# A change to a kernel

A Trainium2 kernel in Tile for eight cores. Each change is traced through the code before it is run; then its result is given, and at the end why.

## The inputs

From the reference program:

~~~python
kernel_name = 'mk_decoder_postln_d1_seqx_r4_80c8ec'
~~~

The reference program's inputs, by name, type and shape, before any split over the cores:

~~~text
x: bfloat16 [2, 512, 1024]
ctx_4096: bfloat16 [2, 1024, 1024]
L0_attn_Wq: bfloat16 [1024, 32, 32]
L0_attn_bq: bfloat16 [32, 32]
L0_attn_Wk: bfloat16 [1024, 32, 8]
L0_attn_bk: bfloat16 [32, 8]
L0_attn_Wv: bfloat16 [1024, 32, 8]
L0_attn_bv: bfloat16 [32, 8]
L0_xattn_x1_scale: bfloat16 [1]
L0_xattn_x1_zp: bfloat16 [1]
L0_xattn_x2_scale: bfloat16 [1]
L0_xattn_x2_zp: bfloat16 [1]
L0_ffn_gate_w: bfloat16 [1024, 8]
L0_ffn_up_w: bfloat16 [1024, 2048]
L0_ffn_down_w: bfloat16 [2048, 1024]
L0_ffn_fc1_w: bfloat16 [1024, 512]
L0_ffn_fc2_w: bfloat16 [512, 1024]
L0_ffn_expert_w: bfloat16 [512, 512]
L0_ffn_ln_gamma: bfloat16 [1024]
L0_ffn_ln_beta: bfloat16 [1024]
~~~

## The kernel

This version passes the check below.

~~~python
import concourse.bass as bass
import concourse.tile as tile
from concourse import mybir
from concourse.libnrt import PhysicalAddress, get_dma_mask_from_physical, logical_to_physical_core_id
from concourse.masks import make_identity
BF = mybir.dt.bfloat16
F32 = mybir.dt.float32
F16 = mybir.dt.float16
ACT = mybir.ActivationFunctionType
ALU = mybir.AluOpType
AX = mybir.AxisListType
EPS = 1e-5
QD = 64
def input_shard_spec():
    return {
        "x": ("core_a", ("core_b", "hbm"), None),
        "ctx_4096": ("core_a", ("core_b", "hbm"), None),
        "L0_attn_Wq": (("core_b", "hbm"), None, None),
        "L0_ffn_expert_w": (("core_b", "hbm"), None),
    }
def chip(arm):
    rank = arm.logical % 8
    phys = [logical_to_physical_core_id(arm.logical - rank + r, arm.node_id_4, trn_type="TRN2") for r in range(8)]
    return rank, arm.pa.phys, phys
def send(cc, arm, dst, src, sem, done):
    rank, me, phys = chip(arm)
    mask = get_dma_mask_from_physical(me, me)
    dsts = [bass.Dst(dst, write_sem=sem.sem)]
    for r in (rank ^ 2, rank ^ 3, rank ^ 1):
        pa = PhysicalAddress.from_phys(phys[r])
        assert get_dma_mask_from_physical(me, phys[r]) == mask
        dsts.append(bass.Dst(dst, rid=pa.rid, pnc=pa.pnc, write_sem=sem.sem))
    cc.remote_dma_fused([bass.RemoteDMATransfer(dma_engine_mask=mask, srcs=[src], dsts=dsts)], local_sem=done)
    return bin(mask).count("1")
def kernel(tc: tile.TileContext, ins: dict, outs: list) -> None:
    nc = tc.nc
    pid = nc.partition_id()
    with (
        nc.allow_low_precision("bf16 activations"),
        tc.sbuf_pool(name="w", bufs=1) as wp,
        tc.sbuf_pool(name="p", bufs=2) as pp,
        tc.psum_pool(name="ps", bufs=1) as ps,
    ):
        gath = wp.tile([128, 8, 2, 512], BF, name="gath")
        wqs = [wp.tile([128, 8, QD], BF, name="wqs%d" % i) for i in range(4)]
        c16 = [wp.tile([128, 4, 1026], F16, name="c16_%d" % i) for i in range(2)]
        em = wp.tile([128, 4, 1024], BF, name="emall")
        behind = wp.tile([128, 1], BF, name="behind")
        order = (1, 2, 3, 4, 5, 6, 7)
        halves = {1: (12, 13), 2: (14, 17), 3: (2, 3), 4: (4, 7)}
        o_d = outs[0].rearrange("b s n -> (b s) n")
        with tc.collective(replica_groups=[list(range(8))], shared_outs=[gath[:]] + [t[:] for t in wqs + c16 + [em]], sems=18) as cc:
            with tc.manual_schedule():
                fin = body(tc, nc, cc, ins, wp, pp, ps, wqs, c16, em)
            for arm in tc.SwitchCoreId([mybir.EngineType.Pool], n=256):
                rank, me, phys = chip(arm)
                cc.wait_inc(cc.sems[9], 16, block_collective=True)
                def put(to, slot, src, sem):
                    pa = PhysicalAddress.from_phys(phys[to])
                    mask = get_dma_mask_from_physical(me, phys[to])
                    cc.remote_dma(slot, src, remote_sem=cc.sems[sem], pid=pa.pnc, routing_id=pa.rid, dma_engine_mask=mask)
                def got(frm, slot, sem):
                    n = bin(get_dma_mask_from_physical(phys[frm], me)).count("1")
                    cc.wait_inc(cc.sems[sem], n, acquire=[slot])
                whole = {5: 5, 6: 15, 7: 6}
                if rank == 0:
                    for r in order:
                        if r in halves:
                            for h in (1, 0):
                                got(r, gath[:, r, h, :], halves[r][1 - h])
                        else:
                            got(5 if r == 7 else r, gath[:, r, :, :], whole[r])
                elif rank in halves:
                    for h in (0, 1) if rank == 3 else (1, 0):
                        put(0, gath[:, rank, h, :], fin[:, h], halves[rank][1 - h])
                elif rank == 7:
                    put(5, gath[:, 7, :, :], fin, 6)
                else:
                    if rank == 5:
                        nc.gpsimd.tensor_copy(behind[:], fin[:, 0, 0:1])
                    put(0, gath[:, rank, :, :], fin, whole[rank])
                    if rank == 5:
                        got(7, gath[:, 7, :, :], 6)
                        put(0, gath[:, 7, :, :], gath[:, 7, :, :], 6)
        with tc.If(pid == 0):
            gath16 = gath[:].rearrange("p r h n -> p (r h) n")
            for j, step, n in ((1, 1, 1), (0, 1, 1), (3, 1, 1), (2, 3, 2), (4, 5, 2), (6, 1, 1), (8, 1, 1), (10, 1, 2), (7, 1, 1), (12, 1, 2), (14, 1, 2)):
                r, h = j // 2, j % 2
                stride = ((j + step) // 2 - r) * 128 * 1024 + ((j + step) % 2 - h) * 512
                to = bass.AP(tensor=o_d.tensor, offset=o_d.offset + r * 128 * 1024 + h * 512, ap=[[1024, 128], [stride, n], [1, 512]])
                src = gath16[:, j:j + step * (n - 1) + 1:step, :] if r else fin[:, h:h + 1, :]
                nc.sync.dma_start(out=to, in_=src)
def body(tc, nc, cc, ins, wp, pp, ps, wqs, c16, em_all):
    pe, dve, act, pool, sp = nc.tensor, nc.vector, nc.scalar, nc.gpsimd, nc.sync
    def W(shape, dt, name):
        return wp.tile(shape, dt, name=name)
    def small(n, name, dt=F32):
        return wp.tile([128, n], dt, name=name)
    def bank(tag, shape=(128, 512), dt=F32, name=None):
        return ps.tile(list(shape), dt, name=name or "ps_" + tag, tag=tag, bufs={"A": 2, "S": 2, "M": 2}.get(tag, 1))
    xs = W([128, 1024], BF, "xs")
    wq = W([128, 2, 1024], BF, "wq")
    wq_mine = [W([128, 2, QD], BF, "wq_mine%d" % i) for i in range(4)]
    wk = W([128, 8, 256], BF, "wk")
    wv = W([128, 8, 256], BF, "wv")
    cx = W([128, 2, 1024], BF, "cx")
    cq = W([128, 2, 1026], F16, "cq")
    fc1 = W([128, 8, 512], BF, "fc1")
    gate = W([128, 8, 8], BF, "gate")
    up = W([128, 8, 2048], BF, "up")
    ew = W([128, 512], BF, "ew")
    down = W([128, 16, 1024], BF, "down")
    fc2 = W([128, 4, 1024], BF, "fc2")
    rows = W([128, 1536], BF, "rows")
    sc = W([128, 4], BF, "sc")
    warm = W([128, 128], BF, "warm")
    ident = W([128, 128], BF, "ident")
    make_identity(nc, ident[:])
    dve.memset(warm[:], 0.0)
    row0 = W([128, 128], BF, "row0")
    dve.memset(row0[:], 0.0)
    dve.memset(row0[0:1, :], 1.0)
    row4 = W([128, 128], BF, "row4")
    dve.memset(row4[:], 0.0)
    dve.memset(row4[0:4, :], 1.0)
    dve.memset(sc[:], 0.0)
    dve.memset(rows[:, 0:1536], 0.0)
    ident16 = W([128, 128], F16, "ident16")
    ones = W([128, 128], BF, "ones")
    pool.memset(ones[:], 1.0)
    eps = W([128, 1], F32, "eps")
    dve.memset(eps[:], EPS)
    dve.tensor_copy(ident16[:], ident[:])
    act.preload_act_table_set("natural_log_exp_and_others")
    for i, n in enumerate(("L0_xattn_x1_scale", "L0_xattn_x1_zp", "L0_xattn_x2_scale", "L0_xattn_x2_zp")):
        (act if i < 2 else pool).dma_start(out=sc[0:1, i:i + 1], in_=ins[n].rearrange("(o n) -> o n", o=1))
    def row(name, at, n):
        src = ins[name]
        src = src.rearrange("(o d) h -> o (d h)", o=1) if len(src.shape) == 2 else src.rearrange("(o n) -> o n", o=1)
        sp.dma_start(out=rows[0:1, at:at + n], in_=src)
    kt = lambda w: w.rearrange("(k p) n -> p k n", p=128)
    kv = lambda w: w.rearrange("(k p) d g -> p k (d g)", p=128)
    wq_f = wq[:].rearrange("p a n -> p (a n)")
    wqp = [wq_f[:, 2 * a:2 * b].rearrange("p (a n) -> p a n", a=2) for a, b in ((0, 512), (512, 768), (768, 1024))]
    w4 = [w.rearrange("p a (c r) -> p a c r", r=4) for w in wqp]
    def wq_load(i):
        a = (0, 512, 768)[i]
        sp.dma_start(out=wqp[i], in_=kv(ins["L0_attn_Wq"])[:, :, a:a + (512, 256, 256)[i]])
    wq_load(0)
    wq_load(1)
    sp.dma_start(out=xs[:], in_=ins["x"][0])
    def wk_load(lo, hi):
        sp.dma_start(out=wk[:, lo:hi, :], in_=kv(ins["L0_attn_Wk"])[:, lo:hi, :])
    wk_load(0, 4)
    wk_load(4, 6)
    row("L0_attn_bk", 1024, 256)
    bq_d = ins["L0_attn_bq"].rearrange("d h -> (d h)")
    sp.dma_start(out=rows[0:4, 0:1021], in_=bass.AP(tensor=bq_d.tensor, offset=bq_d.offset, ap=[[1, 4], [1, 1021]]))
    wk_load(6, 8)
    row("L0_attn_bv", 1280, 256)
    junk = bank("A", name="junk")
    for _ in range(20):
        pe.matmul(junk[:, 0:128], lhsT=warm[:], rhs=warm[:], start=True, stop=True)
    def wq_sum(i):
        n = 128 if i else 64
        t = bank("AS"[i < 2], (128, 128), name="wsum")
        for r in range(4):
            rhs = w4[i][:, :, :, r] if i else w4[i][:, 1, :, r]
            pe.matmul(t[:], lhsT=ident[:], rhs=rhs, start=(r == 0), stop=(r == 3))
        if i:
            act.copy(wq_mine[i + 1][:].rearrange("p a n -> p (a n)"), t[:])
        else:
            for j in range(2):
                act.copy(wq_mine[j][:, 1, :], t[:, QD * j:QD * j + QD])
                dve.tensor_reduce(wq_mine[j][:, 0, :], w4[0][:, 0, QD * j:QD * j + QD, :], axis=AX.X, op=ALU.add)
    wq_sem = (12, 13, 14, 17)
    def wq_send(parts, then=None):
        for arm in tc.SwitchCoreId([mybir.EngineType.Pool], n=256):
            rank = arm.logical % 8
            for i in parts:
                n = send(cc, arm, wqs[i][:, 2 * (rank % 4):2 * (rank % 4) + 2, :], wq_mine[i][:], cc.sems[wq_sem[i]], cc.sems[9])
                cc.wait_inc(cc.sems[9], n, acquire_for_writing=[wq_mine[i][:]])
            if then:
                then()
        for i in parts:
            cc.wait_inc(cc.sems[wq_sem[i]], 64, acquire=[wqs[i][:]])
    wq_sum(0)
    wq_sum(1)
    xr = small(256, "xr")
    xs4 = xs[:].rearrange("p (c r) -> p c r", r=4)
    wq_send((0,), lambda: pool.memset(wq_f[0:1, 1536:1537], 0.0))
    pool.tensor_tensor(out=xr[:, 128:256], in0=xs4[:, 128:256, 0], in1=xs4[:, 128:256, 1], op=ALU.add)
    wq_send((1, 2))
    wq_load(2)
    sp.dma_start(out=ew[:], in_=ins["L0_ffn_expert_w"][:, :])
    sp.dma_start(out=wv[:], in_=kv(ins["L0_attn_Wv"]))
    def filler(n, tile_):
        for _ in range(n):
            pe.matmul(tile_, lhsT=warm[:], rhs=warm[:], start=True, stop=True)
    filler(3, junk[:, 0:128])
    xT = W([128, 8, 128], BF, "t_x")
    for c, b in enumerate("TVMM"):
        tp = bank(b, (128, 2, 128), BF, "tp_x")
        for k in range(2):
            pe.transpose(tp[:, k, :], xs[:, 256 * c + 128 * k:256 * c + 128 * k + 128], ident[:])
        (act.copy if c % 2 else dve.tensor_copy)(xT[:, 2 * c:2 * c + 2, :], tp[:])
    dve.tensor_reduce(xr[:, 0:128], xs4[:, 0:128, :], axis=AX.X, op=ALU.add)
    for r in (2, 3):
        pool.tensor_tensor(out=xr[:, 128:256], in0=xr[:, 128:256], in1=xs4[:, 128:256, r], op=ALU.add)
    for i in range(2):
        sp.dma_start(out=cx[:, i, :], in_=kt(ins["ctx_4096"][0])[:, i, :])
    up_d = kt(ins["L0_ffn_up_w"])
    k_sb = W([128, 32, 8], BF, "k_sb")
    q_sb = W([128, 32, 8], BF, "q_sb")
    v_sb = W([128, 8, 32], BF, "v_sb")
    bq4 = rows[:, 0:1024].rearrange("p (c r) -> p r c", r=4)[:, 0, :]
    def bias(ts, b, start):
        for t, n, m in ts:
            pe.matmul(t[:], lhsT=row0[:], rhs=rows[:, b + n:b + m], start=start, stop=False)
    def kv_proj(ts, w, ks, start=True):
        for k in ks:
            for t, n, m in ts:
                pe.matmul(t[:], lhsT=xT[:, k, :], rhs=w[:, k, n:m], start=(start and k == 0), stop=(k == 7))
    def q_proj(tag, i):
        c = slice(QD * i, QD * i + QD)
        t = bank(tag, (128, QD), name="q_ps")
        pe.matmul(t[:], lhsT=row4[:], rhs=bq4[:, c], start=True, stop=False)
        for k in range(8):
            pe.matmul(t[:], lhsT=xT[:, k, :], rhs=wqs[i][:, k, :], start=False, stop=(k == 7))
        act.copy(q_sb[:].rearrange("p d g -> p (d g)")[:, c], t[:])
    kp = [(bank("A", (128, 160), name="k_ps"), 0, 160), (bank("T", (128, 96), name="k_ps"), 160, 256)]
    kv_proj(kp, wk, range(4))
    scp = bank("V", (128, 4), name="scp")
    pe.matmul(scp[:], lhsT=row0[:], rhs=sc[:], start=True, stop=True)
    scf = small(4, "scf")
    dve.tensor_copy(scf[:], scp[:])
    rs = small(4, "rs")
    dve.reciprocal(rs[:], scf[:])
    offs = small(4, "offs")
    dve.tensor_scalar(out=offs[:], in0=scf[:], scalar1=1024.0, scalar2=None, op0=ALU.add)
    kv_proj(kp, wk, (4, 5))
    bias(kp, 1024, False)
    kv_proj(kp, wk, (6, 7))
    for (t, n, m), copy in zip(kp, (dve.tensor_copy, act.copy)):
        copy(k_sb[:].rearrange("p e g -> p (e g)")[:, n:m], t[:])
    q_proj("A", 0)
    q_proj("S", 1)
    q_proj("S", 2)
    y1 = [bank("M", name="y1") for _ in range(2)]
    for h in range(2):
        pe.matmul(y1[h][:], lhsT=ident[:], rhs=xs[:, 512 * h:512 * h + 512], start=True, stop=True)
    wq_sum(2)
    vp = [(bank("A", (128, 256), name="v_ps"), 0, 256)]
    bias(vp, 1280, True)
    ewT = wq[:, 0, 0:512].rearrange("p (m k) -> p m k", m=4)
    ewp = bank("V", (128, 4, 128), BF, "ewp")
    for m in range(4):
        pe.transpose(ewp[:, m, :], ew[:, 128 * m:128 * m + 128], ident[:])
    act.copy(ewT, ewp[:])
    noff = small(1, "noff")
    act.activation(noff[:], offs[:, 1:2], ACT.Copy, scale=-1.0)
    noff2 = small(1, "noff2")
    act.activation(noff2[:], offs[:, 3:4], ACT.Copy, scale=-1.0)
    lnrs = small(1, "lnrs")
    act.activation(lnrs[:], rs[:, 0:1], ACT.Ln)
    s1 = small(5, "s1")
    s2 = small(5, "s2")
    DV = GV = 6
    p1s, ss, p2s, avs = {}, {}, {}, {}
    def P1(q, dv=DV):
        p1s[q] = p1 = pp.tile([128, 8, 32, 8], BF, name="p1", tag="p1", bufs=3)
        for eng, lo, hi in ((dve, 0, dv), (pool, dv, 8)):
            n = hi - lo
            eng.tensor_tensor(
                out=p1[:, lo:hi],
                in0=q_sb[:, 8 * q + lo:8 * q + hi, None, :].broadcast_to([128, n, 32, 8]),
                in1=k_sb[:, None, :, :].broadcast_to([128, n, 32, 8]),
                op=ALU.mult,
            )
    def S(q, mid=None):
        ss[q] = s = bank("S", (128, 8, 32), name="s")
        for g in range(8):
            if g == 4 and mid:
                mid()
            pe.matmul(s[:].rearrange("p d e -> p (d e)"), lhsT=ident[:], rhs=p1s[q][:, :, :, g].rearrange("p d e -> p (d e)"), start=(g == 0), stop=(g == 7))
    nms = {}
    def NM(q):
        nms[q] = nm = pp.tile([128, 8], BF, name="nm", tag="nm")
        dve.tensor_reduce(nm[:], ss[q][:], axis=AX.X, op=ALU.max, negate=True)
    def MX(q):
        s = ss[q]
        pe.matmul(s[:], lhsT=ident[:], rhs=nms[q][:, :, None].broadcast_to([128, 8, 32]), start=False, stop=True, skip_group_check=True)
    def EX(q):
        p2s[q] = p2 = pp.tile([128, 9, 8, 32], BF, name="p2", tag="p2", bufs=3)
        act.activation(p2[:, 8], ss[q][:], ACT.Exp, scale=float(1.0 / 32 ** 0.5))
    def P2(q, parts=1):
        p2 = p2s[q]
        w = 32 // parts
        for c in range(parts):
            es = slice(w * c, w * c + w)
            for eng, lo, hi in ((pool, GV, 8), (dve, 0, GV)):
                n = hi - lo
                eng.tensor_tensor(
                    out=p2[:, lo:hi, :, es],
                    in0=p2[:, 8:9, :, es].broadcast_to([128, n, 8, w]),
                    in1=v_sb[:, lo:hi, None, es].broadcast_to([128, n, 8, w]),
                    op=ALU.mult,
                )
    def AV(q, mid=None, at=12):
        avs[q] = av = bank("VT"[q % 2], (128, 8, 9), name="av")
        for e in range(32):
            if e == at and mid:
                mid()
            pe.matmul(av[:], lhsT=ident[:], rhs=p2s[q][:, :, :, e].rearrange("p g d -> p d g"), start=(e == 0), stop=(e == 31))
    ats = {}
    sa = small(4, "sa")
    def AT1(q):
        av = avs[q]
        rc = pp.tile([128, 8], F32, name="rc", tag="rc")
        dve.reciprocal(rc[:], av[:, :, 8])
        ats[q] = at = pp.tile([128, 8, 8], BF, name="at", tag="at")
        dve.scalar_tensor_tensor(
            out=at[:], in0=av[:, :, 0:8], scalar=1.0, in1=rc[:, :, None].broadcast_to([128, 8, 8]),
            op0=ALU.mult, op1=ALU.mult, accum_out=sa[:, q:q + 1],
        )
    def MO(q):
        at = ats[q]
        atf = at[:].rearrange("p d g -> p (d g)")
        wt = pp.tile([128, 64], F32, name="wt", tag="wt")
        dve.scalar_tensor_tensor(out=wt[:], in0=xr[:, 64 * q:64 * q + 64], scalar=0.5, in1=atf, op0=ALU.mult, op1=ALU.add)
        dve.scalar_tensor_tensor(out=s1[:, q + 1:q + 2], in0=sa[:, q:q + 1], scalar=4 / 1024.0, in1=s1[:, q:q + 1], op0=ALU.mult, op1=ALU.add)
        wj = pp.tile([128, 64], F32, name="wj", tag="wj")
        dve.tensor_tensor_reduce(
            out=wj[:], in0=atf, in1=wt[:], scale=4 / 1024.0, scalar=s2[:, q:q + 1],
            op0=ALU.mult, op1=ALU.add, accum_out=s2[:, q + 1:q + 2],
        )
    def AT2(q):
        at = ats[q]
        h, c = q // 2, 256 * (q % 2)
        pe.matmul(
            y1[h][:, c:c + 256], lhsT=ident[:],
            rhs=at[:].rearrange("p d g -> p (d g)")[:, :, None].broadcast_to([128, 64, 4]),
            start=False, stop=True, skip_group_check=True,
        )
    csum = small(2, "csum")
    def CC(k):
        dve.tensor_scalar(out=cx[:, k, :], in0=cx[:, k, :], scalar1=lo[:], scalar2=hi[:], op0=ALU.max, op1=ALU.min)
    def CA(k):
        act.activation(cq[:, k, 0:1024], cx[:, k, :], ACT.Identity, bias=offs[:, 3:4], scale=rs[:, 2:3], accum_out=csum[:, k:k + 1])
        act.activation(cq[:, k, 1024:1025], csum[:, k:k + 1], ACT.Identity, bias=noff2[:], scale=1.0 / 1024)
    def CS(k, then):
        for arm in tc.SwitchCoreId([mybir.EngineType.Pool], n=256):
            n = send(cc, arm, c16[k][:, arm.logical % 4, :], cq[:, k, :], cc.sems[10 + k], cc.sems[9])
            then()
            cc.wait_inc(cc.sems[9], n, acquire_for_writing=[cq[:, k, :]])
        cc.wait_inc(cc.sems[10 + k], 64, acquire=[c16[k][:]])
    def mx(q):
        if q not in nms:
            NM(q)
        MX(q)
        EX(q)
    P1(0, 7)
    wq_send((3,), lambda: pool.memset(fc2[0:1, 0, 0:1], 0.0))
    sp.dma_start(out=fc2[:], in_=kt(ins["L0_ffn_fc2_w"]))
    bet = W([128, 1024], BF, "bet")
    sp.dma_start(out=bet[:], in_=ins["L0_ffn_ln_beta"][:].partition_broadcast(128))
    P1(1)
    lo = small(1, "lo")
    dve.scalar_tensor_tensor(out=lo[:], in0=scf[:, 3:4], scalar=-1.0, in1=scf[:, 2:3], op0=ALU.mult, op1=ALU.mult)
    S(0)
    P1(2)
    hi = small(1, "hi")
    dve.scalar_tensor_tensor(out=hi[:], in0=scf[:, 2:3], scalar=255.0, in1=lo[:], op0=ALU.mult, op1=ALU.add)
    kv_proj(vp, wv, range(8), False)
    act.copy(v_sb[:], vp[0][0][:].rearrange("p (e g) -> p g e", g=8))
    mx(0)
    q_proj("A", 3)
    CC(0)
    CC(1)
    dve.memset(cq[:, :, 1025:1026], 1.0)
    S(1)
    P2(0)
    CA(0)
    CS(0, lambda: pool.memset(fc1[0:1, 0, 0:1], 0.0))
    sp.dma_start(out=fc1[:], in_=kt(ins["L0_ffn_fc1_w"]))
    sp.dma_start(out=gate[:], in_=kt(ins["L0_ffn_gate_w"]))
    def mid():
        mx(1)
    S(2, mid=mid)
    P1(3)
    NM(2)
    AV(0)
    P2(1)
    CA(1)
    mx(2)
    sq = wk[:, 0:4, :].rearrange("p a b -> p (a b)")
    act.activation(sq[:, 0:256], xr[:], ACT.Copy, scale=1 / 1024.0, accum_out=s1[:, 0:1])
    sx = small(1, "sx")
    act.activation(sq, xs[:], ACT.Square, scale=1 / 32.0, accum_out=sx[:])
    act.activation(s2[:, 0:1], sx[:], ACT.Identity, bias=eps[:])
    AT1(0)
    S(3)
    CS(1, lambda: pool.memset(up[0:1, 0, 0:1], 0.0))
    for c in range(4):
        sp.dma_start(out=up[:, :, 512 * c:512 * c + 512], in_=up_d[:, :, 512 * c:512 * c + 512])
    gam = W([128, 1024], BF, "gam")
    sp.dma_start(out=gam[:], in_=ins["L0_ffn_ln_gamma"][:].partition_broadcast(128))
    P2(2)
    AV(1, mid=lambda: mx(3), at=26)
    AT2(0)
    s12 = small(1, "s12")
    dve.tensor_tensor(out=s12[:], in0=scf[:, 0:1], in1=scf[:, 2:3], op=ALU.mult)
    ns12 = small(1, "ns12")
    dve.tensor_scalar(out=ns12[:], in0=s12[:], scalar1=-1.0, scalar2=None, op0=ALU.mult)
    MO(0)
    ns12z = small(1, "ns12z")
    dve.tensor_tensor(out=ns12z[:], in0=ns12[:], in1=offs[:, 3:4], op=ALU.mult)
    AT1(1)
    P2(3, 2)
    AV(2, mid=lambda: AT2(1), at=20)
    y01 = W([128, 512], F32, "y01")
    act.copy(y01[:], y1[0][:])
    AT1(2)
    MO(1)
    MO(2)
    AV(3, mid=lambda: AT2(2), at=26)
    AT1(3)
    MO(3)
    emp = [bank("A", name="emp") for _ in range(2)]
    def em_mm(h, ms):
        for m in ms:
            pe.matmul(emp[h][:], lhsT=ewT[:, m, :], rhs=fc2[:, m, 512 * h:512 * h + 512], start=(m == 0), stop=(m == 3))
    em_mm(0, range(3))
    AT2(3)
    em_mm(0, (3,))
    em_mm(1, range(4))
    junk = bank("V", name="junk2")
    filler(6, junk[:, 0:128])
    def ln_rstd(var, bias, name):
        l = small(1, name + "_l")
        act.activation(l[:], var, ACT.Ln, bias=bias)
        r = small(1, name + "_r")
        act.activation(r[:], l[:], ACT.Exp, scale=-0.5)
        return r
    mean1 = s1[:, 4:5]
    mm = small(1, "mm")
    act.activation(mm[:], sa[:, 3:4], ACT.Square, bias=s1[:, 3:4], scale=4 / 1024.0)
    l1 = small(1, "l1")
    act.activation(l1[:], mm[:], ACT.Ln, bias=s2[:, 4:5], scale=-1.0)
    qa = small(1, "qa")
    act.activation(qa[:], l1[:], ACT.Exp, scale=-0.5, bias=lnrs[:])
    qb = small(1, "qb")
    dve.scalar_tensor_tensor(out=qb[:], in0=mean1, scalar=qa[:], in1=offs[:, 1:2], op0=ALU.mult, op1=ALU.subtract, reverse1=True)
    q1 = W([128, 1024], F16, "q1")
    def qclamp(cs):
        z = q1[:, cs]
        dve.tensor_scalar(out=z, in0=z, scalar1=1024.0, scalar2=1279.0, op0=ALU.max, op1=ALU.min)
    qt = [slice(256 * c, 256 * c + 256) for c in range(4)]
    q1T = W([128, 8, 128], F16, "q1T")
    qtp = [bank(t, (128, 2, 128), F16, "tp_q1") for t in "SVST"]
    def qtr(c):
        for j in range(2):
            pe.transpose(qtp[c][:, j, :], q1[:, 256 * c + 128 * j:256 * c + 128 * j + 128], ident16[:])
    def qevac(c):
        to, frm = q1T[:, 2 * c:2 * c + 2, :], qtp[c][:]
        if c % 2:
            dve.tensor_scalar(out=to, in0=frm, scalar1=offs[:, 1:2], scalar2=None, op0=ALU.subtract)
        else:
            act.activation(to, frm, ACT.Identity, bias=noff[:])
    for c in (2, 3):
        act.activation(q1[:, qt[c]], y1[1][:, 256 * c - 512:256 * c - 256], ACT.Identity, bias=qb[:], scale=qa[:])
    for c, eng in ((0, dve), (1, pool)):
        eng.tensor_scalar(out=q1[:, qt[c]], in0=y01[:, qt[c]], scalar1=qa[:], scalar2=qb[:], op0=ALU.mult, op1=ALU.add)
    for c in range(4):
        qclamp(qt[c])
        qtr(c)
    for c in range(4):
        qevac(c)
    em_mine = wq[:, 1, :]
    for h in range(2):
        act.copy(em_mine[:, 512 * h:512 * h + 512], emp[h][:])
    for arm in tc.SwitchCoreId([mybir.EngineType.Pool], n=256):
        send(cc, arm, em_all[:, arm.logical % 4, :], em_mine, cc.sems[16], cc.sems[9])
        pool.memset(down[0:1, 0, 0:1], 0.0)
        pool.memset(down[0:1, 0, 512:513], 0.0)
    cc.wait_inc(cc.sems[16], 64, acquire=[em_all[:]])
    dn_d = kt(ins["L0_ffn_down_w"])
    for c in range(2):
        sp.dma_start(out=down[:, 8 * c:8 * c + 8, 0:512], in_=dn_d[:, 8 * c:8 * c + 8, 0:512])
    for n in (512, 768):
        sp.dma_start(out=down[:, :, n:n + 256], in_=dn_d[:, :, n:n + 256])
    x1n = fc2[:, 2, :]
    xa = small(1, "xa")
    dve.tensor_tensor(out=xa[:], in0=qa[:], in1=scf[:, 0:1], op=ALU.mult)
    xo = small(1, "xo")
    dve.tensor_scalar(out=xo[:], in0=mean1, scalar1=xa[:], scalar2=-1.0, op0=ALU.mult, op1=ALU.mult)
    o = [bank("S", name="o0"), bank("S", (128, 256), name="o1"), bank("A", (128, 256), name="o2")]
    ocols = [slice(0, 512), slice(512, 768), slice(768, 1024)]
    x2 = wk[:, 0:4, :].rearrange("p a b -> p (a b)")
    x2T = W([128, 8, 128], BF, "x2T")
    def xmm(i, ks):
        for k in ks:
            pe.matmul(o[i][:], lhsT=q1T[:, k, :], rhs=c16[k % 2][:, k // 2, ocols[i]], start=(k == 0), stop=(k == 7))
    def xout(i):
        dve.scalar_tensor_tensor(out=x2[:, ocols[i]], in0=o[i][:], scalar=s12[:], in1=x1n[:, ocols[i]], op0=ALU.mult, op1=ALU.add)
    om = bank("V", (128, 2), name="om")
    tps = [bank(t, (128, 4, 128), BF, "tp_x2") for t in "TV"]
    def tpx(ks):
        for k in ks:
            pe.transpose(tps[k // 4][:, k % 4, :], x2[:, 128 * k:128 * k + 128], ident[:])
    def tevac(eng, a, b):
        t = tps[a // 4][:, a % 4:a % 4 + b - a, :]
        (act.copy if eng is act else dve.tensor_copy)(x2T[:, a:b, :], t)
    xmm(0, range(2))
    for k in range(8):
        pe.matmul(om[:], lhsT=q1T[:, k, :], rhs=c16[k % 2][:, k // 2, 1024:1026], start=(k == 0), stop=(k == 7))
    xmm(0, range(2, 8))
    xmm(1, range(8))
    xp = small(1, "xp")
    dve.tensor_scalar(out=xp[:], in0=om[:, 0:1], scalar1=ns12[:], scalar2=xo[:], op0=ALU.mult, op1=ALU.add)
    xq = small(1, "xq")
    dve.scalar_tensor_tensor(out=xq[:], in0=om[:, 1:2], scalar=ns12z[:], in1=xp[:], op0=ALU.mult, op1=ALU.add)
    act.activation(x1n[:, 0:512], y1[0][:], ACT.Identity, bias=xq[:], scale=xa[:])
    dve.tensor_scalar(out=x1n[:, 512:1024], in0=y1[1][:], scalar1=xa[:], scalar2=xq[:], op0=ALU.mult, op1=ALU.add)
    st2 = W([128, 2, 6], F32, "st2")
    lat = bank("A", (128, 4, 128), name="lat")
    def fc1_mm(ks):
        for m in range(4):
            for k in ks:
                pe.matmul(
                    lat[:, m, :], lhsT=fc1[:, k, 128 * m:128 * m + 128], rhs=x2T[:, k, :],
                    start=(m == 0 and k == 0), stop=(k == 7), skip_group_check=True,
                )
    xout(0)
    tpx(range(4))
    tevac(act, 0, 4)
    xmm(2, range(8))
    xout(1)
    tpx((4, 5))
    tevac(act, 4, 6)
    fc1_mm(range(4))
    xout(2)
    tpx((6, 7))
    tevac(dve, 6, 8)
    fc1_mm((4, 5))
    fc1_mm((6, 7))
    for h in range(2):
        dve.bn_stats(st2[:, h, :], x2[:, 512 * h:512 * h + 512])
    mv2 = small(2, "mv2")
    dve.bn_aggr(mv2[:], st2[:].rearrange("p a b -> p (a b)"))
    ve2 = small(1, "ve2")
    dve.tensor_scalar(out=ve2[:], in0=mv2[:, 1:2], scalar1=EPS, scalar2=None, op0=ALU.add)
    eps3 = small(1, "eps3")
    dve.tensor_scalar(out=eps3[:], in0=ve2[:], scalar1=ve2[:], scalar2=EPS, op0=ALU.mult, op1=ALU.mult)
    lg = bank("T", (128, 8), name="lg")
    for k in range(8):
        pe.matmul(lg[:], lhsT=x2T[:, k, :], rhs=gate[:, k, :], start=(k == 0), stop=(k == 7))
    rstd2 = ln_rstd(ve2[:], 0.0, "ln2")
    top = small(8, "top")
    dve.max(top[:], lg[:])
    rw = small(1, "rw")
    dve.tensor_tensor(out=rw[:], in0=top[:, 0:1], in1=top[:, 1:2], op=ALU.add)
    drw = W([128, 128], BF, "drw")
    dve.tensor_scalar(out=drw[:], in0=ident[:], scalar1=rw[:], scalar2=None, op0=ALU.mult)
    hT = fc2[:, 0:2, :].rearrange("p a (b n) -> p (a b) n", n=128)
    def up_chunk(c):
        hp = bank("S", (128, 4, 128), name="hp")
        for j in range(4):
            m = 4 * c + j
            for k in range(8):
                pe.matmul(hp[:, j, :], lhsT=up[:, k, 128 * m:128 * m + 128], rhs=x2T[:, k, :], start=(k == 0), stop=(k == 7))
        rT = pp.tile([128, 4, 128], BF, name="rT", tag="rT")
        act.activation(rT[:], hp[:], ACT.Relu)
        dve.tensor_tensor(out=hT[:, 4 * c:4 * c + 4, :], in0=rT[:], in1=rT[:], op=ALU.mult)
    up_chunk(0)
    rwb = bank("A", (128, 128), name="rwb")
    pe.matmul(rwb[:], lhsT=ones[:], rhs=drw[:], start=True, stop=True)
    rwb_sb = W([128, 128], F32, "rwb_sb")
    act.copy(rwb_sb[:], rwb[:])
    eT = W([128, 4, 128], BF, "eT")
    dve.tensor_tensor(out=eT[:], in0=lat[:], in1=rwb_sb[:, None, :].broadcast_to([128, 4, 128]), op=ALU.mult)
    xb = wk[:, 4:8, :].rearrange("p a b -> p (a b)")
    act.activation(xb, x2, ACT.Copy, scale=rstd2[:])
    up_chunk(1)
    pool.tensor_tensor(out=xb, in0=xb, in1=bet[:], op=ALU.add)
    up_chunk(2)
    up_chunk(3)
    nident = W([128, 128], BF, "nident")
    dve.tensor_scalar(out=nident[:], in0=ident[:], scalar1=-1.0, scalar2=None, op0=ALU.mult)
    fg = wv[:, 0:4, :].rearrange("p a b -> p (a b)")
    djunk = xT[:].rearrange("p a b -> p (a b)")
    ajunk = xs
    cols = [slice(0, 512), slice(512, 768), slice(768, 896), slice(896, 1024)]
    last, head = cols[3], slice(0, 896)
    N = 1024.0
    def dots(out, a, b, scale, init=0.0, junk=None):
        dve.tensor_tensor_reduce(out=junk, in0=a, in1=b, scale=scale, scalar=init, op0=ALU.mult, op1=ALU.add, accum_out=out)
    stx = W([128, 2, 6], F32, "stx")
    for h in range(2):
        dve.bn_stats(stx[:, h, :], xb[:, 512 * h:512 * h + 512])
    mvx = small(2, "mvx")
    dve.bn_aggr(mvx[:], stx[:].rearrange("p a b -> p (a b)"))
    vxe = small(1, "vxe")
    dve.tensor_scalar(out=vxe[:], in0=mvx[:, 1:2], scalar1=EPS, scalar2=None, op0=ALU.add)
    xc = x2
    dve.tensor_scalar(out=xc, in0=xb, scalar1=mvx[:, 0:1], scalar2=None, op0=ALU.subtract)
    su = W([128, 3, 3], F32, "su")
    uu = small(3, "uu")
    sg = small(2, "sg")
    gg = small(1, "gg")
    act.activation(ajunk[:, head], gam[:, head], ACT.Copy, scale=-1.0, accum_out=sg[:, 0:1])
    act.activation(ajunk[:, head], gam[:, head], ACT.Square, scale=1 / 32.0, accum_out=gg[:])
    dots(sg[:, 1:2], xc[:, head], gam[:, head], -2 / N, junk=djunk[:, head])
    f = [bank("M", name="f0"), bank("M", (128, 256), name="f1"), bank("A", (128, 128), name="f2"), bank("T", (128, 128), name="f3")]
    st3 = W([128, 4, 6], F32, "st3")
    for i in range(4):
        c = cols[i]
        for m in range(16):
            pe.matmul(f[i][:], lhsT=hT[:, m, :], rhs=down[:, m, c], start=(m == 0), stop=False)
        for k in range(4):
            pe.matmul(f[i][:], lhsT=eT[:, k, :], rhs=em_all[:, k, c], start=False, stop=(k == 3))
        if i < 3:
            before = lambda j: su[:, i - 1, j:j + 1] if i else 0.0
            dots(su[:, i, 0:1], f[i][:], gam[:, c], 1.0, before(0), fg[:, c])
            dve.bn_stats(st3[:, i, :], f[i][:])
            act.activation(ajunk[:, c], fg[:, c], ACT.Square, scale=1 / 32.0, accum_out=uu[:, i:i + 1])
            dots(su[:, i, 1:2], fg[:, c], xc[:, c], 2 / N, before(1), djunk[:, c])
            n = c.stop - c.start
            at = (c.start + 512) % 1024
            dots(su[:, i, 2:3], fg[:, c], gam[:, c], -2 / N, before(2), djunk[:, at:at + n])
    uu3 = small(1, "uu3")
    dve.tensor_reduce(uu3[:], uu[:], axis=AX.X, op=ALU.add)
    dve.bn_stats(st3[:, 3, :], f[3][:])
    mv3 = small(2, "mv3")
    dve.bn_aggr(mv3[:], st3[:].rearrange("p a b -> p (a b)"))
    m3 = mv3[:, 0:1]
    ycols = [slice(512, 720), slice(720, 1024), slice(0, 304), slice(304, 512)]
    y3 = [bank(b, (128, c.stop - c.start), name="y3") for b, c in zip("SVSM", ycols)]
    for i in (0, 2, 3):
        pe.matmul(y3[i][:], lhsT=ident[:], rhs=fg[:, ycols[i]], start=True, stop=False)
    l3 = small(1, "l3")
    act.activation(l3[:], mv3[:, 1:2], ACT.Ln, bias=eps3[:])
    dm = W([128, 128], BF, "dm")
    act.activation(dm[:], nident[:], ACT.Copy, scale=m3)
    se = small(1, "se")
    dve.scalar_tensor_tensor(out=fg[:, last], in0=f[3][:], scalar=m3, in1=gam[:, last], op0=ALU.subtract, op1=ALU.mult, accum_out=se[:])
    s3 = W([128, 1], BF, "s3")
    act.activation(s3[:], l3[:], ACT.Exp, scale=0.5)
    ee1 = small(1, "ee1")
    act.activation(ajunk[:, last], fg[:, last], ACT.Square, scale=1 / 32.0, accum_out=ee1[:])
    s3f = small(1, "s3f")
    act.copy(s3f[:], s3[:])
    n = small(2, "n")
    dve.scalar_tensor_tensor(out=n[:], in0=sg[:], scalar=m3, in1=su[:, 2, 0:2], op0=ALU.mult, op1=ALU.add)
    t = small(1, "t")
    pool.tensor_scalar(out=t[:], in0=gg[:], scalar1=m3, scalar2=su[:, 2, 2:3], op0=ALU.mult, op1=ALU.add)
    ee0 = small(1, "ee0")
    pool.tensor_scalar(out=ee0[:], in0=t[:], scalar1=m3, scalar2=uu3[:], op0=ALU.mult, op1=ALU.add)
    dr = W([128, 128], BF, "dr")
    pool.tensor_scalar(out=dr[:], in0=ident[:], scalar1=s3[:], scalar2=None, op0=ALU.mult)
    pe.matmul(y3[1][:], lhsT=ident[:], rhs=fg[:, ycols[1]], start=True, stop=False)
    for i in range(4):
        c = slice(ycols[i].start, min(ycols[i].stop, last.start))
        pe.matmul(y3[i][:, 0:c.stop - c.start], lhsT=dm[:], rhs=gam[:, c], start=False, stop=False)
    xe = small(1, "xe")
    dots(xe[:], fg[:, last], xc[:, last], 2 / N, 0.0, djunk[:, 0:128])
    m4 = small(1, "m4")
    dve.tensor_scalar(out=m4[:], in0=n[:, 0:1], scalar1=se[:], scalar2=1 / N, op0=ALU.add, op1=ALU.mult)
    dm4 = W([128, 128], BF, "dm4")
    act.activation(dm4[:], nident[:], ACT.Copy, scale=m4[:])
    xi0 = small(1, "xi0")
    dve.scalar_tensor_tensor(out=xi0[:], in0=s3[:], scalar=vxe[:], in1=n[:, 1:2], op0=ALU.mult, op1=ALU.add)
    w = small(1, "w")
    dve.scalar_tensor_tensor(out=w[:], in0=m4[:], scalar=m4[:], in1=ee0[:], op0=ALU.mult, op1=ALU.subtract, reverse1=True)
    xi = small(1, "xi")
    dve.tensor_tensor(out=xi[:], in0=xi0[:], in1=xe[:], op=ALU.add)
    ve = small(1, "ve")
    dve.tensor_tensor(out=ve[:], in0=ee1[:], in1=w[:], op=ALU.add)
    for i in range(4):
        pe.matmul(y3[i][:], lhsT=dr[:], rhs=xc[:, ycols[i]], start=False, stop=i in (0, 3))
        if i in (1, 2):
            pe.matmul(y3[i][:], lhsT=dm4[:], rhs=ones[:, 0:1].broadcast_to([128, 304]), start=False, stop=True)
    l4 = small(1, "l4")
    act.activation(l4[:], xi[:], ACT.Ln, bias=ve[:], scale=s3f[:])
    rstd4 = small(1, "rstd4")
    act.activation(rstd4[:], l4[:], ACT.Exp, scale=-0.5)
    fin = W([128, 1024], BF, "fin")
    for i in range(4):
        c = ycols[i]
        if i in (0, 3):
            dve.tensor_scalar(out=fin[:, c], in0=y3[i][:], scalar1=m4[:], scalar2=rstd4[:], op0=ALU.subtract, op1=ALU.mult)
        else:
            act.activation(fin[:, c], y3[i][:], ACT.Copy, scale=rstd4[:])
    return fin[:].rearrange("p (h n) -> p h n", h=2)
~~~

## The check

Each version is built for the chip and then run in the instruction-level simulator with its race detector on. The run must end, and the outputs must be finite and agree with the reference within bounds. A version can fail by a data race, a semaphore race, a deadlock, NaN or inf, wrong values, a read of memory that it has not written, or a refusal by the build. The simulator fills memory that was never written with NaN and refuses most reads of bytes that still belong to an earlier tile. Tile gives a tile its slot at its first write; tiles of one tag take their slots in the order in which the code first writes them, while other ready work may be reordered; a deadlock over slots is found when the kernel is built.

## Change 1, to the kernel above

~~~diff
--- before.py
+++ after.py
@@ -648,8 +648,6 @@
     act.activation(s3[:], l3[:], ACT.Exp, scale=0.5)
     ee1 = small(1, "ee1")
     act.activation(ajunk[:, last], fg[:, last], ACT.Square, scale=1 / 32.0, accum_out=ee1[:])
-    s3f = small(1, "s3f")
-    act.copy(s3f[:], s3[:])
     n = small(2, "n")
     dve.scalar_tensor_tensor(out=n[:], in0=sg[:], scalar=m3, in1=su[:, 2, 0:2], op0=ALU.mult, op1=ALU.add)
     t = small(1, "t")
@@ -670,20 +668,20 @@
     act.activation(dm4[:], nident[:], ACT.Copy, scale=m4[:])
     xi0 = small(1, "xi0")
     dve.scalar_tensor_tensor(out=xi0[:], in0=s3[:], scalar=vxe[:], in1=n[:, 1:2], op0=ALU.mult, op1=ALU.add)
-    w = small(1, "w")
-    dve.scalar_tensor_tensor(out=w[:], in0=m4[:], scalar=m4[:], in1=ee0[:], op0=ALU.mult, op1=ALU.subtract, reverse1=True)
+    mm4 = small(1, "mm4")
+    dve.tensor_tensor(out=mm4[:], in0=m4[:], in1=m4[:], op=ALU.mult)
     xi = small(1, "xi")
     dve.tensor_tensor(out=xi[:], in0=xi0[:], in1=xe[:], op=ALU.add)
+    w = small(1, "w")
+    dve.tensor_tensor(out=w[:], in0=ee1[:], in1=mm4[:], op=ALU.subtract)
     ve = small(1, "ve")
-    dve.tensor_tensor(out=ve[:], in0=ee1[:], in1=w[:], op=ALU.add)
+    dve.scalar_tensor_tensor(out=ve[:], in0=xi[:], scalar=s3[:], in1=ee0[:], op0=ALU.mult, op1=ALU.add)
     for i in range(4):
         pe.matmul(y3[i][:], lhsT=dr[:], rhs=xc[:, ycols[i]], start=False, stop=i in (0, 3))
         if i in (1, 2):
             pe.matmul(y3[i][:], lhsT=dm4[:], rhs=ones[:, 0:1].broadcast_to([128, 304]), start=False, stop=True)
-    l4 = small(1, "l4")
-    act.activation(l4[:], xi[:], ACT.Ln, bias=ve[:], scale=s3f[:])
     rstd4 = small(1, "rstd4")
-    act.activation(rstd4[:], l4[:], ACT.Exp, scale=-0.5)
+    pool.tensor_scalar(out=rstd4[:], in0=ve[:], scalar1=w[:], scalar2=-0.5, op0=ALU.add, op1=ALU.pow)
     fin = W([128, 1024], BF, "fin")
     for i in range(4):
         c = ycols[i]
~~~

### Trace

1. The diff, in order.
 - Hunk 1 deletes the fp32 tile `s3f` and its `act.copy`.
 - Hunk 2a replaces the old `w` with `mm4` (vector product m4*m4) and redefines `w` as `ee1 - mm4`, after `xi`.
 - Hunk 2b redefines `ve` as `xi*s3 + ee0`.
 - Hunk 2c deletes `l4` and its Ln, and moves `rstd4` from a scalar-engine Exp to `pool.tensor_scalar` with add, then pow -0.5.
 - No semaphore, PSUM bank or index changes. All touched tiles are [128, 1] in the bufs=1 pool `wp`.

2. Does any reader of a removed name remain? `s3f` was read only as `scale=s3f[:]` in the `l4` line, and `l4` only in the old Exp; both readers go. `s3` stays, with readers `dr`, `xi0` and now `ve`. `rstd4` is read in the `fin` loop, as `scalar2=rstd4[:]` and `scale=rstd4[:]`. No name dangles.

3. Is the algebra the same?
 - Old: `w` is m4*m4 combined with ee0 under `op1=ALU.subtract, reverse1=True`, so ee0 - m4². Then `ve` = ee1 + ee0 - m4². The Ln argument is s3*xi + ve = s3*xi + ee1 + ee0 - m4², and Exp at scale -0.5 gives that to the power -1/2.
 - New: `ve` = xi*s3 + ee0; `w` = ee1 - m4²; `rstd4` = (ve + w)^(-0.5).
 - The sum is s3*xi + ee0 + ee1 - m4². The new subtract carries no reverse flag, and `in0=ee1, in1=mm4` gives ee1 - m4², the sign wanted.

4. Can regrouping make NaN through a negative base? `w` alone may be negative, since ee1 covers only the last 128 columns, but only the full sum is raised to the power. That sum is the same variance that went into Ln before, where a non-positive value would also have been fatal. All the new scalar tiles use `small`'s default F32. Rounding moves by a few fp32 steps, while `fin` is bf16. The old factor `s3f` was a copy of bf16 `s3`, so the value multiplied is unchanged too.

5. Is each operand written before its first read? `s3` comes from the Exp on `l3`; `ee1` from the Square's accumulator; `ee0` from pool; `m4` from `n` and `se`. `mm4` precedes `w`; `xi` precedes both `w` and `ve`; both precede `rstd4`. Every writer is earlier in program order under the same name.

6. Are the operands legal?
 - `mm4` and `w` are plain fp32 SBUF `tensor_tensor` operations; reading m4 twice is harmless.
 - `ve` takes the bf16 pointer `scalar=s3[:]` beside fp32 streams. The Trainium skill's VectorE page says a [P, 1] scalar is read at its own dtype and converted on load, any 1/2/4-byte dtype; only two pointer scalars must match, and here there is one. The kernel's `dr` line already gives a bf16 `s3` as pointer scalar to a `tensor_scalar`.
 - The pool instruction reads `ve` and `w`, both in SBUF, and writes SBUF, so the PSUM ban on GpSimd is not met. One fp32 pointer plus an immediate is the form `xo` uses on the vector engine.
 - `ALU.pow` on pool appears nowhere else in the kernel, and the Trainium skill does not say whether GpSimd has it. This stays a residual doubt, not a finding.

7. Does moving `rstd4` to pool create a cycle? Pool's stream near the end is `t`, `ee0`, `dr`, `rstd4`, then the final `SwitchCoreId` with `cc.wait_inc(cc.sems[9], 16, ...)` and the puts of `fin`. `rstd4` waits on vector `ve` and `w`. Those need `ee0` (earlier on pool), `ee1` (on scalar, ahead of `dm4`), `xi` and `m4`. The vector `fin` pieces wait on `rstd4`, and pool reaches the puts only after it. The vector engine's `w` now waits for `ee1`, which scalar issues before `dm4`, the instruction that waits on `m4`. Every arrow points back in program order, so no wait closes a loop.

8. Is any ordering lost? `rstd4` crosses pool to vector and pool to scalar; `ve` and `w` cross vector to pool. All are tile accesses whose dependencies are tracked, and none is hand-synchronised. The removed scalar instructions carried no `cc` wait, so no counted increment changes. The matmul loop on `y3` keeps its start and stop flags and does not read `rstd4`.

9. Space: `s3f` and `l4` leave, `mm4` arrives, so the total falls. Activation tables: the preload call remains and the other Ln and Exp calls are unchanged.

10. Weighing: the value is identical in algebra, the order is tracked and the dependencies run forward. The riskiest new access is pool's read of `ve` and `w` into `rstd4`, closed by both tiles being written on the vector engine just above and tracked across engines. What remains is possible refusal of `pow` on pool or of the bf16 scalar in `scalar_tensor_tensor`; no printed line supports either. The forecast is a pass.

Verdict before the run: it passes the check (chance of passing: 87 in 100).

### Result

The version was refused by the build.

~~~text
AssertionError: tensor_scalar on nc.gpsimd: op0=add and op1=pow must each be one of bypass, add, subtract, mult, max, min, is_equal, is_gt, is_ge, is_le, is_lt, the Pool engine's TENSOR_SCALAR op set (neuron-cc: NCC_IXCG966 "Instruction engine check failed (Pool)"; a bit-vector op pair is a Vector-engine-only form there, NCC_IBIR766). not_equal and the bit-vector ops run on nc.vector.tensor_scalar; divide, pow, mod and abs_max on neither engine's tensor_scalar
~~~

## Trying a fix

The message refuses a `tensor_scalar` on `nc.gpsimd` with `op0=add` and `op1=pow`. The only such call is the new `pool.tensor_scalar(out=rstd4[:], ...)` line of hunk 2c. Its allowed list holds `add` but not `pow`, and the message adds that `pow` is on neither engine's `tensor_scalar`, so renaming `pool` to `dve` would not help. Step 6 left this as a doubt and step 10 weighed it away. The other Pool `tensor_scalar` calls (the `q1` chunk, `t`, `ee0`, `dr`) use `mult` and `add`, which are listed. A repair has to form (`ve` + `w`)^(-0.5) by legal instructions. The scalar engine does it with `Ln` of `ve` with bias `w`, then `Exp` at scale -0.5, as the kernel did before; `s3f` stays removed and the regrouped `ve` and `w` stay.

~~~diff
--- before.py
+++ after.py
@@ -682,5 +682,7 @@
             pe.matmul(y3[i][:], lhsT=dm4[:], rhs=ones[:, 0:1].broadcast_to([128, 304]), start=False, stop=True)
     rstd4 = small(1, "rstd4")
-    pool.tensor_scalar(out=rstd4[:], in0=ve[:], scalar1=w[:], scalar2=-0.5, op0=ALU.add, op1=ALU.pow)
+    l4 = small(1, "l4")
+    act.activation(l4[:], ve[:], ACT.Ln, bias=w[:])
+    act.activation(rstd4[:], l4[:], ACT.Exp, scale=-0.5)
     fin = W([128, 1024], BF, "fin")
     for i in range(4):
~~~

No `pow` remains, and `Ln` with a [128, 1] fp32 bias followed by `Exp` is the form the kernel used for `l1` and `qa`. The argument is still s3*xi + ee0 + ee1 - m4². Space grows by one small tile, `l4`, offset by the removed `s3f`. The bf16 `scalar=s3[:]` in `ve` comes before the refused line in program order and was not the one refused, though a later pass could still object. A pass is likely. Chance of passing: 93 in 100.

The patched version passed the check.

The run confirms that the build accepts the `Ln` and `Exp` lines, and with them the bf16 `scalar=s3[:]`, and that the values agree with the reference; the patched version was not run on a chip. The patch cures the fault for the check. It gives up the move of `rstd4` to Pool as a single instruction, so `l4` and the scalar engine's `Ln` and `Exp` come back, and it keeps the regrouped `ve` and `w` and the removal of `s3f`.

## Why change 1 failed

The deciding rule is the build's, and it comes from the message: each op of a `tensor_scalar` has to be in the engine's own set, whatever the operands are. Before the change the final root was an `Ln` and an `Exp` on the scalar engine, so no line needed a power op, and the printed Pool `tensor_scalar` calls stayed with `mult` and `add`.

On a chip. The build refuses this version, so no program exists and nothing reaches a chip.

The trace in hindsight. Step 6 went wrong. It saw that "`ALU.pow` on pool appears nowhere else in the kernel", then left it as "a residual doubt, not a finding". It compared the line with `xo` for operand form, though `xo` uses `mult` twice and says nothing about `pow`. Step 10 then counted the lack of a supporting line in favour of a pass.

The printed code did hold a hint: every reciprocal root is built by `Ln` followed by `Exp` at `scale=-0.5` (`ln_rstd`, `qa`, the old `rstd4`), and no `pow` occurs on any engine. That is a hint, not the rule, which stands in the message.

Step 10's other doubt, the bf16 scalar in `scalar_tensor_tensor`, is answered by the patched version, which keeps that `ve` line and passes. The algebra of step 3 holds; the patched version uses the same sum.

To carry over. When a change gives an engine's `tensor_scalar` an ALU op that the kernel does not already use in that engine's `tensor_scalar`, check that op against the engine's own op set apart from the operands' dtype and memory; `pow` is refused in Pool's `tensor_scalar` and, by the message, in the Vector engine's `tensor_scalar` too.
